# A change to a kernel

A Trainium2 kernel in raw Bass. Each change is traced through the code before it is run; then its result is given, and at the end why.

## The inputs

From the reference program:

~~~python
kernel_name = 'mk_conv_seq_d2_conv_nchw96_r2_13c71b'
~~~

The reference program's inputs, by name, type and shape:

~~~text
x: float32 [16, 48, 32, 32]
L0_conv_fc1_w: float32 [48, 48]
L0_conv_fc1_b: float32 [48]
L0_conv_fc1_s: float32 [48]
L0_conv_fc1_t: float32 [48]
L0_conv_ew: float32 [96, 96]
L0_conv_eb: float32 [96]
L0_conv_es: float32 [96]
L0_conv_et: float32 [96]
L0_conv_fc2_w: float32 [48, 96]
L0_conv_fc2_b: float32 [48]
L0_conv_fc2_s: float32 [48]
L0_conv_fc2_t: float32 [48]
L1_conv_w_f: float32 [192, 96, 3, 3]
L1_conv_b_f: float32 [192]
L1_conv_w_b: float32 [192, 96, 3, 3]
L1_conv_b_b: float32 [192]
L1_conv_w_proj: float32 [48, 96]
L1_conv_gamma: float32 [48]
L1_conv_beta: float32 [48]
~~~

## The kernel

This version passes the check below. Parts that the changes do not touch are left out, as marked.

~~~python
from contextlib import ExitStack
import concourse.bass as bass
from concourse import mybir
F32 = mybir.dt.float32
F32R = mybir.dt.float32r
U16 = mybir.dt.uint16
BF16 = mybir.dt.bfloat16
ALU = mybir.AluOpType
ACT = mybir.ActivationFunctionType
AX_X = mybir.AxisListType.X
P = 128
B, C, H, W = 16, 48, 32, 32
O = 2 * C
WS = 8
NODES = WS * WS
K = 9
KN = K - 1
PAIRS = B // 2
WROWS = H // WS
GROUPS = WROWS * PAIRS
WIN = 2 * (W // WS)
GN = WIN * NODES
HG = GN // 2
CHUNK = 512
CHUNKS = GROUPS * HG // CHUNK
HALF = 64
TOP = HALF + C
# ... lines 28 to 30 left out
SLOT = (W + 1) * B + 2
TAPS = 3
BX = B // 2
NX = BX * W
# ... lines 35 to 38 left out
def build(nc, xs, xrow, w1, ones_sel, col1, jcol, wedge, edge_scale, edge_shift, ident9, w2, col2,
          wl, wp, gb, comb, out):
    y_d = nc.dram_tensor("y_d", [2, 2, C, GROUPS * HG], F32, kind="Internal").ap()
    xn_d = nc.dram_tensor("xn_d", [2, C + 1, GROUPS * HG], F32, kind="Internal").ap()
    idx_d = nc.dram_tensor("idx_d", [GROUPS, WIN, NODES, KN], U16, kind="Internal").ap()
    x1_d = nc.dram_tensor("x1_d", [H, C, B, W], F32, kind="Internal").ap()
    hist_d = nc.dram_tensor("hist_d", [H, 2, C, B, W], F32, kind="Internal").ap()
    with ExitStack() as ctx:
        def sem(name):
            return ctx.enter_context(nc.semaphore(name))
        def sb_in(stack):
            return lambda name, shape, dt: stack.enter_context(nc.sbuf_tensor(name, shape, dt))
        sb = sb_in(ctx)
        with ExitStack() as sx:
            a = sb_in(sx)
# ... lines 54 to 66 stand in the diff
            t1 = a("t1", [P, 2], F32)
            t1_root = a("t1_root", [P, 1], F32)
            y_sq = a("y_sq", [P, 3, CHUNK], F32)
            nrm = a("nrm", [CHUNKS, CHUNK], F32)
            nmax = a("nmax", [CHUNKS, CHUNK], F32)
            nunit = a("nunit", [CHUNKS, CHUNK], F32)
            inv = a("inv", [CHUNKS, CHUNK], F32)
# ... lines 74 to 81 stand in the diff
            we_hi = a("we_hi", [P, 3, O], F32R)
            we_lo = a("we_lo", [P, 3, O], F32R)
            w2_sb = a("w2_sb", [O, C], F32)
            col2_sb = a("col2_sb", [P, 3], F32)
            t2 = a("t2", [P, 2], F32)
            with ExitStack() as s1:
                a = sb_in(s1)
                y_hl = a("y_hl", [P, 2, GN], F32R)
# ... lines 90 to 98 left out
                kl = a("kl", [P, 2, GN], F32)
# ... lines 100 to 109 left out
                minus = a("minus", [P, P], F32R)
                mask_l = a("mask_l", [NODES, 2, NODES], BF16)
                mask_r = a("mask_r", [NODES, Q, NODES], BF16)
        with ExitStack() as s2:
            a = sb_in(s2)
            wp_sb = a("wp_sb", [O, HALF], F32)
            gb_sb = a("gb_sb", [P, 2], F32)
            comb_sb = a("comb_sb", [P, 2, P], F32)
            bst = a("bst", [P, H // 2, 6], F32)
# ... lines 119 to 138 stand in the diff
        p_keys = ctx.enter_context(nc.psum_tensor("p_keys", [P, 512], F32))
        p_out = ctx.enter_context(nc.psum_tensor("p_out", [P, 512], F32))
        p_fc1 = (pz[:, 0], pz[:, 1], pz[:, 2])
        p_nrm = (p_keys, p_out)
        def p_inv(c):
            if c < CHUNKS // 2:
                return p_keys[:, :] if c % 2 else pz[:, 3]
            return pz[:, c % 4]
        p_y = (p_edge[:, 0], p_edge[:, 1])
# ... lines 148 to 160 stand in the diff
        def reg(v, lo, n):
            return slice(v + lo, v + lo + n) if isinstance(v, int) else bass.ds(v + lo, n)
        def later(v, n=1):
            return not isinstance(v, int) or v >= n
        def nth(j, b, k):
            return j * 2 + (b + k), (b + k) % 2, j + (b + k) // 2
        def exists(g):
            return not isinstance(g, int) or 0 <= g < GROUPS
        def turns(engine, turn):
            for b in range(2):
                turn(0, b)
            with engine.Fori(1, GROUPS // 2 - 3) as j:
                for b in range(2):
                    turn(j, b)
            for j in range(GROUPS // 2 - 3, GROUPS // 2):
                for b in range(2):
                    turn(j, b)
        def passed(engine, name):
# ... lines 179 to 194 stand in the diff
            sp.dma_start(col1_sb[:], col1).then_inc(S["consts0"], 16)
            sp.dma_start(sel_sb[:], ones_sel).then_inc(S["sel_here"], 16)
            for s in range(2):
                sp.dma_start(id_raw[HALF * s:HALF * s + HALF], ident9).then_inc(S["own_loaded"], 16)
            for dst, src in ((we_raw, wedge), (we_add, edge_shift)):
                sp.dma_start(dst[0:C], src[0:C]).then_inc(S["consts1"], 16)
                sp.dma_start(dst[C:O + 1], src[HALF:TOP + 1]).then_inc(S["consts1"], 16)
# ... lines 202 to 211 left out
            def store_unit(q):
                sp.wait_ge(S["unit_ready"], q + 1)
                for h in range(2):
                    dst = xn_d[h, C:C + 1].rearrange("o (q c n) -> (o q) c n", q=2, n=CHUNK)[q]
# ... lines 216 to 251 left out
            def store_x1(g, b, n):
                sp.wait_ge(S["x1_sum"], g + 1)
                wr = g // PAIRS
                p = g % PAIRS
                for h in range(2):
                    dst = x1_d[reg(wr * WS, 0, WS), :, reg(p, h * PAIRS, 1)]
# ... lines 258 to 285 left out
            sp.wait_ge(S["xn_stored1"], 32)
# ... lines 287 to 293 left out
            for b in range(4):
                sp.wait_ge(S[f"y_stored{b}"], 32 * (CHUNKS // 4))
# ... lines 296 to 298 left out
            sp.wait_ge(S["xn_stored2"], 32 * (CHUNKS // 2 - 2))
            load_keys(4, 0, 2)
            for c in range(10, CHUNKS):
                store_xn(c)
# ... lines 303 to 348 stand in the diff
                for q, row in ((0, s), (1, s * -1 + (H - 1))):
# ... lines 350 to 365 stand in the diff
            sp.wait_ge(S["x1r_pads"], 1)
            with sp.Fori(0, 2) as j:
                for b in range(2):
                    i = j * 8 + 4 * b
                    sp.dma_start(x1r[0:C, reg(i, 0, 4)], x1_d[reg(i, H // 2, 4)].rearrange("r c b w -> c r (b w)")) \
# ... lines 371 to 386 left out
        def _(pe):
            pe.wait_ge(S["consts0"], 32)
            def norms(c):
                q, at = c // (CHUNKS // 2), c % (CHUNKS // 2)
# ... lines 391 to 400 left out
            def inverse(c):
                q, at = c // (CHUNKS // 2), c % (CHUNKS // 2)
# ... lines 403 to 413 left out
            def keys(g, b, n):
# ... lines 415 to 419 left out
                for w in range(WIN):
                    lo, at = NODES * w, NODES * (w // 2)
                    mm = pe.matmul(p_keys[HALF * (w % 2):HALF * (w % 2) + HALF, at:at + NODES],
# ... lines 423 to 425 left out
            def edges(g, b, n):
# ... lines 427 to 429 left out
                for t in range(Q):
# ... lines 431 to 434 left out
                    mm = pe.matmul(o, lhs, we_lo[0:O + 1, 0:2].rearrange("p a o -> p (a o)"), start=False, stop=True,
                                   skip_group_check=True)
                mm.then_inc(S["edge_mm"], 1)
            def edges_rest(g, b, n):
                pe.wait_ge(S["ab_high"], g + 1)
                for k in range(2):
                    mm = pe.matmul(p_edge[:, k, 0:4 * O], minus[:],
# ... lines 442 to 444 left out
            def own(g, b, n):
# ... lines 446 to 449 left out
                for h in range(2):
# ... lines 451 to 453 left out
                    mm = pe.matmul(o, we_lo[0:O + 1, 2], rhs, start=False, stop=True)
                mm.then_inc(S["self_mm"], 1)
            def gather(g, t, b):
# ... lines 457 to 461 left out
                for n, (part, which, moving) in enumerate(((ab_hi, 1, onehot[:, b, t]), (ab_lo, 1, onehot[:, b, t]),
                                                           (ab_hi, 0, ident[:]), (ab_lo, 0, ident[:]))):
                    for s in range(2):
                        rows = slice(HALF * s, HALF * s + HALF)
                        mm = pe.matmul(pz[0:O, 2 * (t % 2) + s, :], part[rows, b, t, which], moving[rows],
# ... lines 467 to 489 left out
            for c in range(1, CHUNKS):
                chunk(c)
                norms(c - 1)
                if c == 10:
                    pe.wait_ge(S["edge_w"], 2)
                    edges(0, 0, 0)
                if c == 12:
                    pe.wait_ge(S["masks_set"], 7)
# ... lines 498 to 504 left out
            pe.wait_ge(S["xn_done"], CHUNKS // 2)
# ... lines 506 to 510 left out
            for c in range(12, CHUNKS):
                inverse(c)
            own(0, 0, 0)
            keys(3, 1, 1)
# ... lines 515 to 543 stand in the diff
                if later(i, 2):
                    pe.wait_ge(S["y_kept"], i - 1)
                for q in range(2):
# ... lines 547 to 570 stand in the diff
            project(14, 0, 7)
            project(15, 1, 7)
            pe.wait_ge(S["fold"], 1)
            for q in range(2):
                mm = pe.matmul(p_comb[:, 4 * q:4 * q + 2], comb_sb[:, q], mv[:, :], start=True, stop=True)
            mm.then_inc(S["comb_mm"], 1)
        @block.scalar
        def _(act):
            parts = (0, 1, 2, 4, 8, 12, CHUNKS)
# ... lines 580 to 583 left out
            act.activation(t1_root[:], col1_sb[:, 1:2], ACT.Sqrt, scale=0.0).then_inc(S["table_here"], 1)
            def chunk(c):
# ... lines 586 to 588 left out
                act.activation(one_row(x_in, c), p_fc1[c % 3], ACT.Identity, bias=t1[:, 1:2],
                               scale=col1_sb[:, 1:2]).then_inc(S["y_ready"], 1)
                act.activation(y_sq[:, c % 3], p_fc1[c % 3], ACT.Square, bias=t1[:, 1:2],
                               scale=col1_sb[:, 1:2]).then_inc(S["y_sq_ready"], 1)
            def roots(q):
                act.wait_ge(S["nrm_done"], CHUNKS // 2 * (q + 1))
# ... lines 595 to 604 left out
            def ab_low(g, b, n):
                act.wait_ge(S["edge_rest"], g + 1)
                act.activation(ab_lo[:, b].rearrange("p (k q) a o -> p k (q a o)", k=2), p_edge[:, :, 0:4 * O],
                               ACT.Copy).then_inc(S["ab_low"], 1)
# ... lines 609 to 613 left out
            def gelu(g, t):
# ... lines 615 to 617 left out
                act.activation(gel[:, t % 2], pz[0:O, 2 * (t % 2):2 * (t % 2) + 2, :], ACT.Gelu) \
                    .then_inc(S["gelus"], 1)
            def fc2_out(g, b, n):
                act.wait_ge(S["fc2_done"], g + 1)
                if later(g):
                    act.wait_ge(S["x1_sum"], g)
                act.activation(side[HALF:TOP], p_out[HALF:TOP, :], ACT.Identity, bias=t2[HALF:TOP, 1:2],
# ... lines 625 to 631 stand in the diff
                        stage(*nth(j, b, k))
                g = nth(j, b, 0)[0]
                gelu(g, 0)
# ... lines 635 to 652 left out
            act.wait_ge(S["t2_ready"], 2)
            self_gelu(0, 0, 0)
            turns(act, turn)
# ... lines 656 to 707 stand in the diff
                    step(j * 2 + (1 + b), 1 - b)
            step(17, 1)
            step(18, 0)
            step(19, 1, projects=True)
            with act.Fori(1, H // 4 - 2) as j:
                for b in range(2):
                    step(j * 2 + (18 + b), b, projects=True)
# ... lines 715 to 721 left out
            with act.Fori(0, H // 2) as i:
                act.activation(one_row(y_sb, i), one_row(y_sb, i), ACT.Relu, bias=st[:, 7:8],
                               scale=st[:, 5:6]).then_inc(S["relus"], 1)
        @block.gpsimd
        def _(pool):
            pool.memset(y_hl[O:P].bitcast(F32), 1.0).then_inc(S["pads_set"], 1)
# ... lines 728 to 734 left out
            for s in range(2):
                rows = slice(32 * s, 32 * s + 32)
# ... lines 737 to 748 left out
            pool.tensor_tensor(we[0:O + 1, 2], we[0:O + 1, 2], we_add[0:O + 1, 0], ALU.add).then_inc(EP, 1)
            pool.wait_ge(EP, 6)
            pool.tensor_copy(we_hi[0:O + 1], we[0:O + 1]).then_inc(S["edge_w"], 1)
            pool.wait_ge(S["edge_w"], 1)
            pool.tensor_tensor(we_lo[0:O + 1], we[0:O + 1], we_hi[0:O + 1].bitcast(F32), ALU.subtract).then_inc(S["edge_w"], 1)
            pool.wait_ge(S["edge_w"], 2)
            for s in range(2):
                rows = slice(HALF * s, HALF * s + HALF)
                for q in range(2):
                    pool.tensor_scalar(minus[rows, NODES * q:NODES * q + NODES], own[rows, :, q],
                                       -1.0 if s == q else 0.0, 1.0, ALU.mult, ALU.mult).then_inc(S["masks_set"], 1)
                pool.wait_ge(S["masks_set"], 2 * s + 2)
            by_use = own[0:NODES].rearrange("p n k -> p k n")
            pool.tensor_scalar(mask_l[:], by_use[:, 0:2], LOWEST, 1.0, ALU.mult, ALU.mult).then_inc(S["masks_set"], 1)
            pool.tensor_copy(mask_r[:], by_use[:, 0:Q]).then_inc(S["masks_set"], 1)
            pool.wait_ge(S["masks_set"], 6)
            pool.tensor_copy(ident[:].rearrange("p (n k) -> p n k", k=KN), own[:, :, 0:KN]).then_inc(S["masks_set"], 1)
            pool.wait_ge(S["masks_set"], 7)
            def pads():
                pool.wait_ge(S["xn_stored0"], 64)
# ... lines 769 to 784 stand in the diff
                if later(n):
                    pool.wait_ge(S[f"x1_stored{b}"], n * 32)
                pool.tensor_tensor(kl[HALF:TOP, b], side[HALF:TOP], kr[HALF:TOP, b], ALU.add) \
# ... lines 788 to 794 stand in the diff
                    pool.wait_ge(S["topk_done"], nth(j, b, 4)[0])
# ... lines 796 to 808 stand in the diff
            dve.tensor_tensor(t1[:, 0:1], col1_sb[:, 0:1], col1_sb[:, 1:2], ALU.mult).then_inc(S["t1_ready"], 1)
            dve.wait_ge(S["t1_ready"], 1)
            dve.tensor_tensor(t1[:, 1:2], t1[:, 0:1], col1_sb[:, 2:3], ALU.add).then_inc(S["t1_ready"], 1)
# ... lines 812 to 819 left out
            def inverses(q):
                dve.wait_ge(S["nrm_ready"], q + 1)
                dve.tensor_scalar(nmax[:], nrm[:], 1e-12, None, ALU.max).then_inc(S["norm_parts"], 1)
                dve.tensor_scalar(nunit[:], nrm[:], 1e12, 1.0, ALU.mult, ALU.min).then_inc(S["norm_parts"], 1)
# ... lines 824 to 856 left out
            def one_hot(g, b, n, half):
# ... lines 858 to 861 left out
                dve.tensor_scalar(onehot[:, b, 2 * half:2 * half + 2], ib[:, b, 2 * half:2 * half + 2],
                                  jcol_sb[:, 0:1], None, ALU.is_equal).then_inc(S["onehots"], 1)
# ... lines 864 to 867 left out
            def maxima(g, b, n, t):
                dve.wait_ge(S["gelus"], g * 4 + (t + 1))
                if t == 0 and later(g, 2):
                    dve.wait_ge(S["fc2_done"], g - 1)
                dst = hmax[:, b, HG * (t // 2):HG * (t // 2) + HG] \
# ... lines 873 to 898 stand in the diff
                maxima(*now, 0)
                on(1, one_hot, 0)
                on(3, topk, 0)
                maxima(*now, 1)
                on(1, one_hot, 1)
                on(3, topk, 1)
# ... lines 905 to 913 stand in the diff
            dve.tensor_tensor(t2[HALF:TOP, 0:1], col2_sb[HALF:TOP, 0:1], col2_sb[HALF:TOP, 1:2], ALU.mult) \
                .then_inc(S["t2_ready"], 1)
            dve.wait_ge(S["t2_ready"], 1)
            dve.tensor_tensor(t2[HALF:TOP, 1:2], t2[HALF:TOP, 0:1], col2_sb[HALF:TOP, 2:3], ALU.add) \
# ... lines 918 to 932 left out
            dve.wait_ge(S["masks_set"], 7)
            for half in range(2):
                one_hot(0, 0, 0, half)
            for c in range(12, CHUNKS):
                normed(c)
# ... lines 938 to 980 stand in the diff
                for b in range(2):
                    step(j * 2 + (1 + b))
            dve.wait_ge(S["consts2"], 48)
            dve.tensor_scalar(wp_sb[:], wp_sb[:], 0.5, None, ALU.mult).then_inc(S["wp_ready"], 1)
            step(17)
            step(18)
# ... lines 987 to 994 left out
            dve.wait_ge(S["y_stats"], H // 2)
# ... lines 996 to 1013 left out
            with dve.Fori(0, H // 4) as j:
                dve.wait_ge(S["relus"], j * 2 + 2)
                for k in range(2):
                    row = one_row(y_sb, j * 2 + k)[0:TOP]
                    dve.tensor_tensor(row, row, one_row(x1r, j * 2 + k)[0:TOP], ALU.add).then_inc(S["summed"], 1)
def kernel(**inputs):
# ... lines 1020 to 1040 left out
    jcol = (np.arange(P, dtype=np.float32) % NODES).reshape(P, 1)
    ewt = f["L0_conv_ew"].T.reshape(2, C, O)
    wedge = z((P, 2, O), np.float32)
    wedge[0:C] = wedge[HALF:TOP] = ewt.transpose(1, 0, 2)
    wedge[TOP, 0] = f["L0_conv_eb"]
    edge_shift = z((P, 2, O), np.float32)
# ... lines 1047 to 1061 stand in the diff
    comb = z((P, 2, P), np.float32)
    for c in range(HALF):
        for q in range(2):
# ... lines 1065 to 1067 left out
    arrays = dict(xs=xs, xrow=xrow, w1=w1, ones_sel=ones_sel, col1=col1, jcol=jcol, wedge=wedge,
                  edge_scale=f["L0_conv_es"], edge_shift=edge_shift, ident9=ident9, w2=w2, col2=col2,
                  wl=wl, wp=wp, gb=gb, comb=comb)
    arrays = {k: np.ascontiguousarray(v) for k, v in arrays.items()}
    nc = bacc.Bacc("TRN2", target_bir_lowering=False, num_devices=1)
    aps = {k: nc.dram_tensor(k, v.shape, F32, kind="ExternalInput").ap()
# ... lines 1074 to 1079 left out
~~~

## The check

Each version is built for the chip and then run in the instruction-level simulator with its race detector on. The run must end, and the outputs must be finite and agree with the reference within bounds. A version can fail by a data race, a semaphore race, a deadlock, NaN or inf, wrong values, a read of memory that it has not written, or a refusal by the build. The simulator fills memory that was never written with NaN and refuses most reads of bytes that still belong to an earlier tile. The race detector takes semaphore waits and drains, with what follows from them, as order. Queue order serves between TensorE's matmuls and transposes, except in the row-tile case below; on another engine it does not order a compute instruction's write after an earlier compute instruction's read, whatever the distance. It also counts as data races, when nothing orders them, two engines on one PSUM bank and 32-partition quadrant, reads included; two matmuls from different row tiles of one tiling mode into one bank and quadrant; and two Pool instructions in which different Q7 cores both read or both write the same 16 partitions, the cores being counted from each operand's start partition. A wait on an engine's compute instruction covers its earlier compute instructions. Most reads of SBUF or PSUM bytes last written under another tensor's name are refused, padding included.

## Change 1, to the kernel above

~~~diff
--- before.py
+++ after.py
@@ -54,13 +54,9 @@
             a("before_stage_a", [P, H // 4, SLOT], F32)
             x_in = a("x_in", [P, CHUNKS, CHUNK], F32)
             y3 = a("y3", [P, 4, 2, CHUNK], F32R)
-        xh_hi = sb("xh_hi", [P, H, SLOT], F32R)
-        with ExitStack() as sx:
-            before_middle = sb_in(sx)("before_middle", [P, H // 4, SLOT], F32)
-            middle = sb_in(sx)("middle", [P, H // 2, SLOT], F32)
+        xh = sb("xh", [P, H, SLOT], F32R)
         with ExitStack() as sx:
             a = sb_in(sx)
-            a("before_norms", [P, H // 4, SLOT], F32)
             w1_sb = a("w1_sb", [P, P], F32)
             sel_sb = a("sel_sb", [P, CHUNKS, 2 * CHUNKS], F32)
             col1_sb = a("col1_sb", [P, 3], F32)
@@ -74,8 +70,17 @@
             unit = a("unit", [CHUNKS, 2, CHUNK], F32)
             inv_hl = a("inv_hl", [HALF, CHUNK], F32R)
             pick = a("pick", [HALF, CHUNKS, HALF], F32R)
-        x1r = middle[:, :, 0:B * W]
-        xh_lo = sb("xh_lo", [P, H, SLOT], F32R)
+        with ExitStack() as sx:
+            a = sb_in(sx)
+            wl_raw = a("wl_raw", [P, 3, 2, 2, TAPS, TOP], F32)
+            wl_head = a("wl_head", [P, 2, 2, TAPS, TOP], F32R)
+            wl_rest = a("wl_rest", [P, 2, 2, 2, TAPS, TOP], F32R)
+        x1r = sb("x1r", [P, H // 2, B * W], F32)
+        w_xh = sb("w_xh", [P, 2, 2, 2, TAPS, TOP], F32R)
+        w_e = sb("w_e", [P, 2, 2, TAPS, TOP], F32R)
+        ht = sb("ht", [P, 2, SLOT], F32R)
+        he = sb("he", [P, 2, SLOT], F32R)
+        c2 = sb("c2", [P, 2, B * W], F32)
         with ExitStack() as s01:
             a = sb_in(s01)
             jcol_sb = a("jcol_sb", [P, 1], F32)
@@ -119,20 +124,13 @@
             mv = a("mv", [P, 2], F32)
             st = a("st", [P, 8], F32)
             a("past_edge_weights", [P, 240], F32)
-            with ExitStack() as s2w:
-                wl_raw = sb_in(s2w)("wl_raw", [P, 2, 2, TAPS, TOP], F32)
+            tif = a("tif", [P, 2, B * W], F32)
+            tgo = a("tgo", [P, 2, B * W], F32)
+            cu = a("cu", [P, 2, B * W], F32)
+            cv = a("cv", [P, 2, B * W], F32)
+            tc = a("tc", [P, 2, B * W], F32)
+            h2 = a("h2", [P, 2, B * W], F32)
             hp = a("hp", [O, 2, 2, B * W], F32)
-            wl_hi = a("wl_hi", [P, 2, 2, TAPS, TOP], F32R)
-            wl_lo = a("wl_lo", [P, 2, 2, TAPS, TOP], F32R)
-            h2 = a("h2", [C, 2, 2, NX], F32)
-            ti = a("ti", [P, 2, NX], F32)
-            tf = a("tf", [P, 2, NX], F32)
-            tg = a("tg", [P, 2, NX], F32)
-            to = a("to", [P, 2, NX], F32)
-            cu = a("cu", [P, 2, NX], F32)
-            cv = a("cv", [P, 2, NX], F32)
-            c2 = a("c2", [P, 2, NX], F32)
-            tc = a("tc", [P, 2, NX], F32)
             y_sb = a("y_sb", [P, H // 2, B * W], F32)
         pz = ctx.enter_context(nc.psum_tensor("pz", [P, 4, 512], F32))
         p_edge = ctx.enter_context(nc.psum_tensor("p_edge", [P, 2, 512], F32))
@@ -148,13 +146,14 @@
         p_comb = p_keys
         names = """consts0 sel_here consts1 x_in0 x_in1 x_in2 x_in3 x_in4 x_in5 t1_ready table_here fc1_done y_ready y_sq_ready nrm_done
             y_hi_ready y_split y_stored0 y_stored1 y_stored2 y_stored3 nrm_ready norm_parts nrows_ready unit_ready pick_set t2_ready inv_mm xn_done
-            xn_stored0 xn_stored1 xn_stored2 xn_stored3 zeros_set rows_set pads_set own_loaded edge_parts edge_w masks_set
+            xn_stored0 xn_stored1 xn_stored2 xn_stored3 zeros_set pads_set own_loaded edge_parts edge_w masks_set
             y_loaded0 y_loaded1 x_loaded0 x_loaded1 xres_loaded0 xres_loaded1 keys_done
             topk_parts topk_done idx_stored0 idx_stored1 idx_here onehots edge_mm edge_rest ab_high ab_low
             self_mm self_gel z_done gelus maxed self_maxed fc2_done z2_ready x1_sum x1_hi x1_split
             x1_stored0 x1_stored1 sp_passed dve_passed
-            wl_loaded wl_scaled wl_split scan_init gates tanh_if tanh_go cells cell_parts tanh_c
-            h2_ready h_hi h_lo hist0 hist1 consts2 wp_ready hp_loaded0 hp_loaded1 y_mm y_kept y_stats
+            wl_loaded wl_scaled wl_split wl_moved scan_init gates tanh_if tanh_go cells cell_parts tanh_c
+            pool_passed x_twin00 x_twin01 x_twin10 x_twin11 x_third0 x_third1
+            h2_ready h_edge h_top h_lo hist0 hist1 consts2 wp_ready hp_loaded0 hp_loaded1 y_mm y_kept y_stats
             fold comb_mm stat x1r_pads x1r_loaded relus summed outs""".split()
         S = {n: sem(n) for n in names}
         block = ctx.enter_context(nc.Block())
@@ -179,16 +178,16 @@
             engine.sem_inc(S[name], 1)
         def one_row(t, i):
             return t[:, reg(i, 0, 1)].rearrange("p o n -> p (o n)")
-        def slots(t, g):
+        def slots(first, g):
             wr, p = g // PAIRS, g % PAIRS
-            return t[HALF:TOP, reg(wr * WS, 0, WS), 0:(W + 1) * B] \
+            return xh[first:first + C, reg(wr * WS, 0, WS), 0:(W + 1) * B] \
                 .rearrange("c r (h n) -> c h r n", h=2)[:, :, :, reg(p * (W + 1), 1, W)]
         def by_row(t):
             return t.rearrange("c (h r w) -> c h r w", h=2, w=W)
-        def h_rows(t, row, x):
-            at = (W + 1) * BX * x + 1
-            return t[0:C, reg(row, 0, 1), at:at + (W + 1) * BX] \
-                .rearrange("p o (b w) -> p (o b) w", w=W + 1)[:, :, 0:W]
+        def h_slots(t, first, d):
+            return t[first:first + C, d, 1:1 + (W + 1) * B].rearrange("p (b w) -> p b w", w=W + 1)[:, :, 0:W]
+        def row_of(s, d):
+            return s if d == 0 else s * -1 + (H - 1)
         @block.sync
         def _(sp):
             sp.dma_start(w1_sb[:], w1).then_inc(S["consts0"], 16)
@@ -303,46 +302,58 @@
             load_y(2, 0, 1)
             store_idx(2, 0, 1)
             spread_idx(2, 0, 1)
-            def fill_rows():
-                sp.wait_ge(S["xn_stored3"], 32 * (CHUNKS // 2 + 1))
-                sp.wait_ge(S["zeros_set"], 4)
-                ones = y_hl[O:O + 16].rearrange("p b n -> p (b n)")[:, 0:SLOT].rearrange("p (o n) -> p o n", o=1)
-                sp.dma_start(xh_hi[C:HALF].bitcast(F32), ones.bitcast(F32).to_broadcast([HALF - C, H, SLOT])) \
-                    .then_inc(S["rows_set"], 16)
-                zeros = minus[C:HALF, NODES:P].rearrange("p (o n) -> p o n", o=1).bitcast(F32)
-                sp.wait_ge(S["masks_set"], 7)
-                sp.dma_start(xh_lo[C:HALF].rearrange("p r n -> p (r n)").rearrange("p (o n) -> p o n", n=NODES)
-                             .bitcast(F32), zeros.to_broadcast([HALF - C, H * SLOT // NODES, NODES])) \
-                    .then_inc(S["rows_set"], 16)
             def load_scan_weights():
-                sp.wait_ge(S["self_mm"], GROUPS)
-                sp.wait_ge(S["onehots"], 2 * GROUPS)
                 sp.dma_start(wl_raw[:], wl).then_inc(S["wl_loaded"], 16)
+            def move_scan_weights():
+                sp.wait_ge(S["wl_split"], 4)
+                for k, first, n in ((0, C, HALF - C), (0, TOP, P - TOP), (1, C + 1, 1), (1, TOP, P - TOP)):
+                    sp.dma_start(w_xh[first:first + n, k].bitcast(F32), wl_rest[first:first + n, k].bitcast(F32)) \
+                        .then_inc(S["wl_moved"], 16)
+            def load_twins(s, d, b):
+                row = row_of(s, d)
+                for first, src in ((C, HALF), (TOP, HALF + 16)):
+                    sp.dma_start(xh[first:first + 16, reg(row, 0, 1), 0:SLOT - 1].bitcast(F32),
+                                 xh[src:src + 16, reg(row, 0, 1), 0:SLOT - 1].bitcast(F32)) \
+                        .then_inc(S[f"x_twin{d}{b}"], 16)
+            def load_third(s, d):
+                if later(s):
+                    sp.wait_ge(S["gates"], s * 4 + (2 * d - 2))
+                src = xh[HALF + 32:TOP, reg(row_of(s, d), 0, 1), 0:SLOT - 1].rearrange("p o n -> p (o n)")
+                sp.dma_start(ht[TOP:P, d, 0:SLOT - 1].bitcast(F32), src.bitcast(F32)) \
+                    .then_inc(S[f"x_third{d}"], 16)
             def turn(j, b):
-                if isinstance(j, int) and nth(j, b, 0)[0] == GROUPS - 1:
+                if isinstance(j, int) and nth(j, b, 0)[0] == GROUPS - 6:
                     load_scan_weights()
-                if isinstance(j, int) and nth(j, b, 0)[0] == 1:
-                    fill_rows()
+                if isinstance(j, int) and nth(j, b, 0)[0] == GROUPS - 2:
+                    for s in range(2):
+                        load_twins(s, 0, s)
+                    sp.wait_ge(S["pads_set"], 9)
+                    load_third(0, 0)
                 for k, stage in ((3, load_y), (0, load_xres), (3, store_idx), (-2, store_x1), (5, load_keys),
                                  (3, spread_idx)):
                     if exists(nth(j, b, k)[0]):
                         stage(*nth(j, b, k))
             turns(sp, turn)
             store_x1(GROUPS - 2, 0, GROUPS // 2 - 1)
+            move_scan_weights()
+            sp.wait_ge(S["x1_hi"], GROUPS)
+            for s in range(2):
+                load_twins(s, 1, s)
+            load_third(0, 1)
             store_x1(GROUPS - 1, 1, GROUPS // 2 - 1)
             for b in range(2):
                 sp.wait_ge(S[f"x1_stored{b}"], 32 * (GROUPS // 2))
+            sp.wait_ge(S["x1_split"], GROUPS)
             sp.dma_start(wp_sb[:], wp).then_inc(S["consts2"], 16)
             sp.dma_start(gb_sb[:], gb).then_inc(S["consts2"], 16)
             sp.dma_start(comb_sb[:], comb).then_inc(S["consts2"], 16)
-            def store_h(s, x):
-                sp.wait_ge(S["h2_ready"], s * 4 + (2 * x + 2))
-                for d, row in ((0, s), (1, s * -1 + (H - 1))):
-                    dst = hist_d[reg(row, 0, 1), d, :, BX * x:BX * x + BX].rearrange("o c b w -> (o c) (b w)")
-                    sp.dma_start(dst, h2[:, x, d]).then_inc(S[f"hist{x}"], 16)
+            def store_h(s, d):
+                sp.wait_ge(S["h2_ready"], s * 2 + (d + 1))
+                dst = hist_d[reg(row_of(s, d), 0, 1), d].rearrange("o c b w -> (o c) (b w)")
+                sp.dma_start(dst, h2[0:C, d]).then_inc(S[f"hist{d}"], 16)
             def load_h(s, b):
-                for x in range(2):
-                    sp.wait_ge(S[f"hist{x}"], s * 32 + 32)
+                for d in range(2):
+                    sp.wait_ge(S[f"hist{d}"], s * 16 + 16)
                     passed(sp, "sp_passed")
                 if later(s, H // 2 + 2):
                     sp.wait_ge(S["y_mm"], s - (H // 2 + 1))
@@ -350,16 +361,24 @@
                     sp.dma_start(hp[:, b, q], hist_d[reg(row, 0, 1)].rearrange("o d c b w -> (o d c) (b w)")) \
                         .then_inc(S[f"hp_loaded{b}"], 16)
             def step(s, b):
-                for x in range(2):
-                    store_h(s, x)
+                for d in range(2):
+                    if not isinstance(s, int) or s + 1 < H:
+                        load_third(s + 1, d)
+                    if isinstance(s, int) and s + 2 < H // 2:
+                        load_twins(s + 2, d, b)
+                    store_h(s, d)
                 if later(s, H // 2 + 1):
                     load_h(s - 1, 1 - b)
             step(0, 0)
-            with sp.Fori(0, H // 4) as j:
+            with sp.Fori(0, H // 4 - 2) as j:
                 for b in range(2):
-                    for x in range(2):
-                        store_h(j * 2 + (1 + b), x)
-            step(17, 1)
+                    s = j * 2 + (1 + b)
+                    for d in range(2):
+                        load_third(s + 1, d)
+                        load_twins(s + 2, d, 1 - b)
+                        store_h(s, d)
+            for s in range(13, 18):
+                step(s, s % 2)
             with sp.Fori(0, H // 4 - 4) as j:
                 for b in range(2):
                     step(j * 2 + (18 + b), b)
@@ -515,29 +534,36 @@
             pe.wait_ge(S["xn_done"], CHUNKS)
             turns(pe, turn)
             fc2(GROUPS - 1, 1, GROUPS // 2 - 1)
-            pe.wait_ge(S["x1_split"], GROUPS)
-            pe.wait_ge(S["zeros_set"], 8)
-            pe.wait_ge(S["rows_set"], 32)
-            pe.wait_ge(S["wl_split"], 2)
-            def gates(s, x):
+            def x_part(s, d, b, n=None):
+                if later(s):
+                    pe.wait_ge(S["tanh_if"], s * 2 + (d - 1))
+                if n is not None:
+                    pe.wait_ge(S[f"x_twin{d}{b}"], n * 32 + 32)
                 for m in range(2):
-                    if later(s):
-                        pe.wait_ge(S["tanh_go" if m else "tanh_if"], s * 8 + (4 * x - 4))
-                    for d in range(2):
-                        if m == 0 and later(s):
-                            pe.wait_ge(S["h_hi"], s * 4 + (2 * x + d - 3))
-                        row = s if d == 0 else s * -1 + (H - 1)
-                        o = pz[0:TOP, 2 * x + m, NX * d:NX * d + NX]
-                        n = 0
-                        for src, wgt in ((xh_hi, wl_hi), (xh_hi, wl_lo), (xh_lo, wl_hi)):
-                            if n == 6 and m == 0 and later(s):
-                                pe.wait_ge(S["h_lo"], s * 4 + (2 * x + d - 3))
-                            for t in range(TAPS):
-                                at = (W + 1) * BX * x + t
-                                rhs = src[0:TOP, reg(row, 0, 1), at:at + (W + 1) * BX] \
-                                    .rearrange("p o (b w) -> p (o b) w", w=W + 1)[:, :, 0:W]
-                                mm = pe.matmul(o, wgt[0:TOP, d, m, t], rhs, start=(n == 0), stop=(n == 8))
-                                n += 1
+                    if m and later(s):
+                        pe.wait_ge(S["tanh_go"], s * 2 + (d - 1))
+                    for t in range(TAPS):
+                        rhs = xh[:, reg(row_of(s, d), 0, 1), t:t + (W + 1) * B] \
+                            .rearrange("p o (b w) -> p (o b) w", w=W + 1)[:, :, 0:W]
+                        pe.matmul(pz[0:TOP, 2 * d + m, :], w_xh[:, 0, d, m, t], rhs, start=(t == 0), stop=False)
+            def h_part(s, d):
+                if later(s):
+                    pe.wait_ge(S["h_top"], s * 2 + (d - 1))
+                    pe.wait_ge(S["h_edge"], s * 2 + (d - 1))
+                def moving(t, rows, k):
+                    return t[rows, d, k:k + (W + 1) * B].rearrange("p (b w) -> p b w", w=W + 1)[:, :, 0:W]
+                for t in range(TAPS):
+                    for m, src in ((0, ht), (1, he)):
+                        rows = slice(HALF * m, HALF * m + C)
+                        pe.matmul(pz[0:TOP, 2 * d + m, :], w_e[rows, d, m, t], moving(src, rows, t),
+                                  start=False, stop=False)
+                if later(s):
+                    pe.wait_ge(S["h_lo"], s * 2 + (d - 1))
+                pe.wait_ge(S[f"x_third{d}"], s * 16 + 16)
+                for m in range(2):
+                    for t in range(TAPS):
+                        mm = pe.matmul(pz[0:TOP, 2 * d + m, :], w_xh[:, 1, d, m, t], moving(ht, slice(0, P), t),
+                                       start=False, stop=(t == TAPS - 1))
                     mm.then_inc(S["gates"], 1)
             def project(i, b, n):
                 pe.wait_ge(S[f"hp_loaded{b}"], n * 32 + 32)
@@ -547,24 +573,44 @@
                     mm = pe.matmul(p_y[b][HALF * q:HALF * q + HALF, :], wp_sb[:, :], hp[:, b, q],
                                    start=True, stop=True)
                 mm.then_inc(S["y_mm"], 1)
-            def step(s, b):
-                for x in range(2):
-                    gates(s, x)
+            def step(s, b, n=None):
+                h_part(s, 0)
+                x_part(s, 1, b, n)
+                h_part(s, 1)
+                if s + 1 < H:
+                    x_part(s + 1, 0, 1 - b)
                 if later(s, H // 2 + 2):
                     project(s - (H // 2 + 2), b, (s - (H // 2 + 2)) // 2)
-            step(0, 0)
-            with pe.Fori(0, H // 4) as j:
+            pe.wait_ge(S["gelus"], 4 * GROUPS)
+            pe.wait_ge(S["wl_split"], 4)
+            pe.wait_ge(S["wl_moved"], 64)
+            pe.wait_ge(S["zeros_set"], 2)
+            x_part(0, 0, 0, 0)
+            h_part(0, 0)
+            pe.wait_ge(S["x1_split"], GROUPS)
+            x_part(0, 1, 0, 0)
+            h_part(0, 1)
+            x_part(1, 0, 1, 0)
+            with pe.Fori(0, H // 4 - 1) as j:
                 for b in range(2):
-                    for x in range(2):
-                        gates(j * 2 + (1 + b), x)
+                    s = j * 2 + (1 + b)
+                    h_part(s, 0)
+                    x_part(s, 1, 1 - b, j + b)
+                    h_part(s, 1)
+                    x_part(s + 1, 0, b, j + 1)
+            step(15, 1, 7)
+            step(16, 0)
             step(17, 1)
             pe.wait_ge(S["wp_ready"], 1)
             step(18, 0)
             step(19, 1)
             with pe.Fori(1, H // 4 - 2) as j:
                 for b in range(2):
-                    for x in range(2):
-                        gates(j * 2 + (18 + b), x)
+                    s = j * 2 + (18 + b)
+                    h_part(s, 0)
+                    x_part(s, 1, b)
+                    h_part(s, 1)
+                    x_part(s + 1, 0, 1 - b)
                     project(j * 2 + b, b, j)
             step(30, 0)
             step(31, 1)
@@ -625,7 +671,7 @@
                                scale=col2_sb[HALF:TOP, 1:2]).then_inc(S["z2_ready"], 1)
             def x1_high(g, b, n):
                 act.wait_ge(S["x1_sum"], g + 1)
-                act.activation(slots(xh_hi, g), by_row(kl[HALF:TOP, b]), ACT.Copy).then_inc(S["x1_hi"], 1)
+                act.activation(slots(HALF, g), by_row(kl[HALF:TOP, b]), ACT.Copy).then_inc(S["x1_hi"], 1)
             def turn(j, b):
                 def on(k, stage):
                     if exists(nth(j, b, k)[0]):
@@ -656,52 +702,41 @@
             x1_high(GROUPS - 2, 0, GROUPS // 2 - 1)
             fc2_out(GROUPS - 1, 1, GROUPS // 2 - 1)
             x1_high(GROUPS - 1, 1, GROUPS // 2 - 1)
-            act.wait_ge(S["scan_init"], 4)
-            def tanh_gate(s, x, m, d, dst, at):
-                act.activation(dst[HALF * d:HALF * d + C, x],
-                               pz[at:at + C, 2 * x + m, NX * d:NX * d + NX], ACT.Tanh) \
-                    .then_inc(S["tanh_go" if m else "tanh_if"], 1)
-            def gate_i(s, x):
-                act.wait_ge(S["gates"], s * 4 + (2 * x + 1))
+            def tanh_i_f(s, d):
+                act.wait_ge(S["gates"], s * 4 + (2 * d + 1))
                 if later(s):
-                    act.wait_ge(S["cell_parts"], s * 2 + (x - 1))
-                for d in range(2):
-                    tanh_gate(s, x, 0, d, ti, 0)
-            def gate_f(s, x):
-                for d in range(2):
-                    tanh_gate(s, x, 0, d, tf, HALF)
-            def gates_g_o(s, x):
-                act.wait_ge(S["gates"], s * 4 + (2 * x + 2))
+                    act.wait_ge(S["cell_parts"], s * 2 + (d - 1))
+                act.activation(tif[0:TOP, d], pz[0:TOP, 2 * d, :], ACT.Tanh).then_inc(S["tanh_if"], 1)
+            def tanh_g_o(s, d):
+                act.wait_ge(S["gates"], s * 4 + (2 * d + 2))
                 if later(s):
-                    act.wait_ge(S["h2_ready"], s * 4 + (2 * x - 2))
-                for d in range(2):
-                    tanh_gate(s, x, 1, d, tg, 0)
-                for d in range(2):
-                    tanh_gate(s, x, 1, d, to, HALF)
+                    act.wait_ge(S["h2_ready"], s * 2 + (d - 1))
+                act.activation(tgo[0:TOP, d], pz[0:TOP, 2 * d + 1, :], ACT.Tanh).then_inc(S["tanh_go"], 1)
+            def tanh_cell(s, d):
+                act.wait_ge(S["cells"], s * 2 + (d + 1))
+                act.activation(tc[HALF:TOP, d], c2[HALF:TOP, d], ACT.Tanh, scale=0.5).then_inc(S["tanh_c"], 1)
+            def h_edge(s, d):
+                act.wait_ge(S["h2_ready"], s * 2 + (d + 1))
+                act.activation(h_slots(he, HALF, d), h2[0:C, d].rearrange("p (b w) -> p b w", w=W), ACT.Copy) \
+                    .then_inc(S["h_edge"], 1)
             def keep(i, b):
                 act.wait_ge(S["y_mm"], i + 1)
                 act.activation(one_row(y_sb, i), p_y[b], ACT.Copy).then_inc(S["y_kept"], 1)
             def step(s, b, projects=False):
-                for x in range(2):
-                    gates_g_o(s, x)
-                    act.wait_ge(S["cells"], s * 2 + (x + 1))
-                    act.activation(tc[0:TOP, x], c2[0:TOP, x], ACT.Tanh, scale=0.5).then_inc(S["tanh_c"], 1)
-                    more = x == 0 or not (isinstance(s, int) and s == H - 1)
-                    following = (s, 1) if x == 0 else (s + 1, 0)
-                    if more:
-                        gate_i(*following)
-                    for d, row in ((0, s + 1), (1, s * -1 + (H - 2))):
-                        if isinstance(s, int) and s == H - 1:
-                            break
-                        act.wait_ge(S["h2_ready"], s * 4 + (2 * x + d + 1))
-                        act.activation(h_rows(xh_hi, row, x), h2[:, x, d].rearrange("p (b w) -> p b w", w=W),
-                                       ACT.Copy).then_inc(S["h_hi"], 1)
-                    if more:
-                        gate_f(*following)
-                    if x == 0 and projects:
+                for d in range(2):
+                    tanh_g_o(s, d)
+                    if d == 0 and later(s):
+                        h_edge(s - 1, 1)
+                    if d == 1 and (not isinstance(s, int) or s + 1 < H):
+                        h_edge(s, 0)
+                    tanh_cell(s, d)
+                    if d == 0:
+                        tanh_i_f(s, 1)
+                    elif not isinstance(s, int) or s + 1 < H:
+                        tanh_i_f(s + 1, 0)
+                    if d == 0 and projects:
                         keep(s - (H // 2 + 3), 1 - b)
-            gate_i(0, 0)
-            gate_f(0, 0)
+            tanh_i_f(0, 0)
             step(0, 0)
             with act.Fori(0, H // 4) as j:
                 for b in range(2):
@@ -769,16 +804,42 @@
                 pool.wait_ge(S["xn_stored1"], 32)
                 pool.wait_ge(S["xn_stored2"], 32 * (CHUNKS // 2 - 2))
                 pool.wait_ge(S["xn_stored3"], 32 * (CHUNKS // 2 + 1))
-                n = 0
-                for part in (slice(0, HALF), slice(HALF, P)):
-                    for t in (xh_hi, xh_lo):
-                        pool.memset(t[part, :, 0:(W + 1) * B + 1:W + 1].bitcast(F32), 0.0).then_inc(S["zeros_set"], 1)
-                        n += 1
-                    pool.wait_ge(S["zeros_set"], n)
-                for t in (xh_hi, xh_lo):
-                    for row in (0, H - 1):
-                        pool.memset(t[0:C, row].bitcast(F32), 0.0).then_inc(S["zeros_set"], 1)
-                pool.wait_ge(S["zeros_set"], 8)
+                for n, part in enumerate((slice(0, HALF), slice(HALF, P))):
+                    pool.memset(xh[part, :, 0:(W + 1) * B + 1:W + 1].bitcast(F32), 0.0).then_inc(S["zeros_set"], 1)
+                    pool.wait_ge(S["zeros_set"], n + 1)
+            def scan_state():
+                for k, (t, rows, v) in enumerate(((ht, slice(32, HALF), 1.0), (ht, slice(0, C), 0.0),
+                                                  (ht, slice(HALF, TOP), 0.0), (he, slice(HALF, TOP), 0.0))):
+                    pool.memset(t[rows].bitcast(F32), v).then_inc(S["pads_set"], 1)
+                    pool.wait_ge(S["pads_set"], 5 + k)
+                pool.memset(c2[HALF:P], 0.0).then_inc(S["pads_set"], 1)
+                pool.wait_ge(S["pads_set"], 9)
+            def scan_weights(part):
+                def scaled(ap, n):
+                    pool.tensor_scalar(ap, ap, 0.5, 1.0, ALU.mult, ALU.mult).then_inc(S["wl_scaled"], 1)
+                    pool.wait_ge(S["wl_scaled"], n)
+                pool.wait_ge(S["x1_sum"], GROUPS - 5 + part)
+                if part == 0:
+                    pool.wait_ge(S["wl_loaded"], 16)
+                    for k in range(3):
+                        scaled(wl_raw[:, k, :, 0], 2 * k + 1)
+                        scaled(wl_raw[:, k, :, 1, :, HALF:TOP], 2 * k + 2)
+                elif part == 1:
+                    scaled(wl_raw[0:C, 1], 7)
+                    scaled(wl_raw[HALF:TOP, 1], 8)
+                    scaled(wl_raw[:, 2], 9)
+                elif part == 2:
+                    pool.tensor_copy(wl_head[:], wl_raw[:, 2]).then_inc(S["wl_split"], 1)
+                    pool.tensor_copy(w_xh[:], wl_raw[:, 0:2]).then_inc(S["wl_split"], 1)
+                    pool.wait_ge(S["wl_split"], 2)
+                elif part == 3:
+                    pool.tensor_tensor(w_e[:], wl_raw[:, 2], wl_head[:].bitcast(F32), ALU.subtract) \
+                        .then_inc(S["wl_split"], 1)
+                    pool.wait_ge(S["wl_split"], 3)
+                else:
+                    pool.tensor_tensor(wl_rest[:], wl_raw[:, 0:2], w_xh[:].bitcast(F32), ALU.subtract) \
+                        .then_inc(S["wl_split"], 1)
+                    pool.wait_ge(S["wl_split"], 4)
             def residual(g, b, n):
                 pool.wait_ge(S["z2_ready"], g + 1)
                 pool.wait_ge(S[f"xres_loaded{b}"], n * 16 + 16)
@@ -788,7 +849,7 @@
                     .then_inc(S["x1_sum"], 1)
             def x1_low(g, b, n):
                 pool.wait_ge(S["x1_hi"], g + 1)
-                pool.tensor_tensor(slots(xh_lo, g), by_row(kl[HALF:TOP, b]), slots(xh_hi, g).bitcast(F32),
+                pool.tensor_tensor(slots(0, g), by_row(kl[HALF:TOP, b]), slots(HALF, g).bitcast(F32),
                                    ALU.subtract).then_inc(S["x1_split"], 1)
             def turn(j, b):
                 if exists(nth(j, b, 3)[0]):
@@ -796,13 +857,31 @@
                 for k, stage in ((-2, x1_low), (-1, residual)):
                     if exists(nth(j, b, k)[0]):
                         stage(*nth(j, b, k))
+                if isinstance(j, int) and GROUPS - 5 <= nth(j, b, 0)[0]:
+                    scan_weights(nth(j, b, 0)[0] - (GROUPS - 5))
+            scan_state()
             pads()
             turns(pool, turn)
             x1_low(GROUPS - 2, 0, GROUPS // 2 - 1)
             residual(GROUPS - 1, 1, GROUPS // 2 - 1)
             x1_low(GROUPS - 1, 1, GROUPS // 2 - 1)
-            pool.wait_ge(S["gates"], 4 * (3 * H // 4 + 1))
+            def h_parts(s, d):
+                pool.wait_ge(S["h2_ready"], s * 2 + (d + 1))
+                passed(pool, "pool_passed")
+                pool.tensor_copy(h_slots(ht, 0, d), h2[0:C, d].rearrange("p (b w) -> p b w", w=W)) \
+                    .then_inc(S["h_top"], 1)
+                pool.wait_ge(S["h_top"], s * 2 + (d + 1))
+                pool.tensor_tensor(h_slots(ht, HALF, d), h2[0:C, d].rearrange("p (b w) -> p b w", w=W),
+                                   h_slots(ht, 0, d).bitcast(F32), ALU.subtract).then_inc(S["h_lo"], 1)
+            for d in range(2):
+                h_parts(0, d)
+            pool.wait_ge(S["wl_moved"], 64)
             pool.memset(x1r[32:HALF], 0.0).then_inc(S["x1r_pads"], 1)
+            pool.wait_ge(S["x1r_pads"], 1)
+            with pool.Fori(0, H // 2 - 1) as j:
+                for b in range(2):
+                    for d in range(2):
+                        h_parts(j * 2 + (1 + b), d)
         @block.vector
         def _(dve):
             dve.wait_ge(S["consts0"], 32)
@@ -873,26 +952,8 @@
                     .rearrange("p (r w c) -> p w r c", r=WS, c=WS)[:, 2 * (t % 2):2 * (t % 2) + 2]
                 dve.tensor_reduce(dst, gel[:, t % 2].rearrange("p w (r c k) -> p w r c k", r=WS, k=KN),
                                   AX_X, ALU.max).then_inc(S["maxed"], 1)
-            def scan_weights(part):
-                if part == 0:
-                    dve.wait_ge(S["wl_loaded"], 16)
-                    n = 0
-                    for aps in ([wl_raw[:, d, 0] for d in range(2)],
-                                [wl_raw[:, d, 1, :, HALF:TOP] for d in range(2)],
-                                [wl_raw[0:C, d] for d in range(2)]):
-                        for ap in aps:
-                            dve.tensor_scalar(ap, ap, 0.5, None, ALU.mult).then_inc(S["wl_scaled"], 1)
-                            n += 1
-                        dve.wait_ge(S["wl_scaled"], n)
-                elif part == 1:
-                    dve.tensor_copy(wl_hi[:], wl_raw[:]).then_inc(S["wl_split"], 1)
-                else:
-                    dve.wait_ge(S["wl_split"], 1)
-                    dve.tensor_tensor(wl_lo[:], wl_raw[:], wl_hi[:].bitcast(F32), ALU.subtract) \
-                        .then_inc(S["wl_split"], 1)
             def turn(j, b):
                 now = nth(j, b, 0)
-                last = not exists(nth(j, b, 1)[0])
                 def on(k, stage, *part):
                     if exists(nth(j, b, k)[0]):
                         stage(*nth(j, b, k), *part)
@@ -905,9 +966,6 @@
                 maxima(*now, 2)
                 maxima(*now, 3)
                 self_max(*now)
-                if last:
-                    for part in range(3):
-                        scan_weights(part)
             for c in range(10):
                 chunk(c)
             dve.wait_ge(S["consts1"], 8 * 16)
@@ -938,43 +996,33 @@
             for part in range(2):
                 topk(2, 0, 1, part)
             turns(dve, turn)
-            for b in range(2):
-                dve.wait_ge(S[f"x1_stored{b}"], 32 * (GROUPS // 2))
-            dve.wait_ge(S["x1_split"], GROUPS)
-            for t in (ti, tf, tg, c2):
-                dve.memset(t[:], 0.0).then_inc(S["scan_init"], 1)
-            dve.wait_ge(S["scan_init"], 4)
-            def cell(s, x, last=False):
-                dve.wait_ge(S["tanh_if"], s * 8 + (4 * x + 4))
+            def cell(s, d):
+                dve.wait_ge(S["tanh_if"], s * 2 + (d + 1))
                 if later(s):
-                    dve.wait_ge(S["cells"], s * 2 + (x - 1))
-                dve.scalar_tensor_tensor(cu[0:TOP, x], tf[0:TOP, x], 1.0, c2[0:TOP, x], ALU.add, ALU.mult)
-                dve.wait_ge(S["tanh_go"], s * 8 + (4 * x + 2))
-                dve.scalar_tensor_tensor(cv[0:TOP, x], ti[0:TOP, x], 1.0, tg[0:TOP, x], ALU.add, ALU.mult) \
+                    dve.wait_ge(S["cells"], s * 2 + (d - 1))
+                else:
+                    dve.wait_ge(S["pads_set"], 9)
+                dve.scalar_tensor_tensor(cu[HALF:TOP, d], tif[HALF:TOP, d], 1.0, c2[HALF:TOP, d], ALU.add, ALU.mult)
+                dve.wait_ge(S["tanh_go"], s * 2 + (d + 1))
+                dve.scalar_tensor_tensor(cv[HALF:TOP, d], tif[0:C, d], 1.0, tgo[0:C, d], ALU.add, ALU.mult) \
                     .then_inc(S["cell_parts"], 1)
-                dve.wait_ge(S["cell_parts"], s * 2 + (x + 1))
-                dve.scalar_tensor_tensor(c2[0:TOP, x], cu[0:TOP, x], 0.5, cv[0:TOP, x], ALU.mult, ALU.add) \
+                dve.wait_ge(S["cell_parts"], s * 2 + (d + 1))
+                dve.scalar_tensor_tensor(c2[HALF:TOP, d], cu[HALF:TOP, d], 0.5, cv[HALF:TOP, d], ALU.mult, ALU.add) \
                     .then_inc(S["cells"], 1)
-                dve.wait_ge(S["tanh_c"], s * 2 + (x + 1))
+                dve.wait_ge(S["tanh_c"], s * 2 + (d + 1))
                 if later(s):
-                    dve.wait_ge(S[f"hist{x}"], s * 32)
-                for d in range(2):
-                    at = HALF * d
-                    dve.scalar_tensor_tensor(h2[:, x, d], to[at:at + C, x], 1.0, tc[at:at + C, x],
-                                             ALU.add, ALU.mult).then_inc(S["h2_ready"], 1)
-                if last:
-                    return
-                for d, row in ((0, s + 1), (1, s * -1 + (H - 2))):
-                    dve.wait_ge(S["h_hi"], s * 4 + (2 * x + d + 1))
-                    dve.tensor_tensor(h_rows(xh_lo, row, x), h2[:, x, d].rearrange("p (b w) -> p b w", w=W),
-                                      h_rows(xh_hi, row, x).bitcast(F32), ALU.subtract).then_inc(S["h_lo"], 1)
+                    dve.wait_ge(S[f"hist{d}"], s * 16)
+                    dve.wait_ge(S["h_edge"], s * 2 + (d - 1))
+                    dve.wait_ge(S["h_lo"], s * 2 + (d - 1))
+                dve.scalar_tensor_tensor(h2[0:C, d], tgo[HALF:TOP, d], 1.0, tc[HALF:TOP, d], ALU.add, ALU.mult) \
+                    .then_inc(S["h2_ready"], 1)
             def stats(i):
                 dve.wait_ge(S["y_kept"], i + 1)
                 dve.bn_stats(one_row(bst, i), one_row(y_sb, i)).then_inc(S["y_stats"], 1)
             def step(s, projects=False):
-                for x in range(2):
-                    cell(s, x, last=isinstance(s, int) and s == H - 1)
-                    if x == 1 and projects:
+                for d in range(2):
+                    cell(s, d)
+                    if d == 1 and projects:
                         stats(s - (H // 2 + 3))
             step(0)
             with dve.Fori(0, H // 4) as j:
@@ -1047,15 +1095,20 @@
     edge_shift[TOP, 0] = f["L0_conv_et"]
     ident9 = np.repeat(np.eye(NODES, dtype=np.float32), K, axis=1)
     w2 = np.ascontiguousarray(f["L0_conv_fc2_w"].T)
-    wl = z((P, 2, 2, TAPS, TOP), np.float32)
+    wl = z((P, 3, 2, 2, TAPS, TOP), np.float32)
     for d, (wn, bn) in enumerate((("L1_conv_w_f", "L1_conv_b_f"), ("L1_conv_w_b", "L1_conv_b_b"))):
         mid = f[wn][:, :, 1, :].reshape(4, C, 2, C, TAPS)
         for gate in range(4):
             m, at = gate // 2, HALF * (gate % 2)
-            t = mid[gate].transpose(1, 2, 3, 0)
-            wl[HALF:TOP, d, m, :, at:at + C] = t[0]
-            wl[0:C, d, m, :, at:at + C] = t[1]
-            wl[C, d, m, 1, at:at + C] = f[bn].reshape(4, C)[gate]
+            wx, wh = mid[gate].transpose(1, 2, 3, 0)
+            cols = slice(at, at + C)
+            wl[0:C, 0, d, m, :, cols] = wl[HALF:TOP, 0, d, m, :, cols] = wx
+            wl[C:HALF, 0, d, m, :, cols] = wx[0:16]
+            wl[TOP:P, 0, d, m, :, cols] = wx[16:32]
+            wl[TOP:P, 1, d, m, :, cols] = wx[32:48]
+            for k in (1, 2):
+                wl[0:C, k, d, m, :, cols] = wl[HALF:TOP, k, d, m, :, cols] = wh
+            wl[C:C + 2, 1, d, m, 1, cols] = f[bn].reshape(4, C)[gate]
     wp = z((O, HALF), np.float32)
     wp[:, 0:C] = f["L1_conv_w_proj"].T
     gb = halves(np.stack([f["L1_conv_gamma"], f["L1_conv_beta"]], 1))
~~~

### Trace

1. The hunks in order.
   - Allocations: `xh` replaces `xh_hi`. `wl_raw`, `wl_head` and `wl_rest` share a base with the norm buffers and `x1r`. After `x1r` come `w_xh`, `w_e`, `ht`, `he`, `c2`.
   - Stage s2: full-width `tif tgo cu cv tc h2`.
   - Names: `wl_moved`, `x_twin*`, `x_third*`, `h_edge`, `h_top`, `pool_passed`; `rows_set` and `h_hi` go.
   - SP: `fill_rows` goes; twin, third and weight moves appear; `hist{d}` counts 16 per step.
   - PE: `gates` becomes `x_part` and `h_part` in banks 2d+m.
   - ACT: joint tanh plus `h_edge`. Pool: `scan_state`, `scan_weights`, `h_parts`. DVE: `cell` per direction; `scan_init` and its x1 waits go. Host: `wl` has three layers.

2. Space. `xh` is 32·530·4 = 67840 bytes, as before. The three weight temporaries take 16128+5376+10752 = 32256, inside `x1r`'s 32768. The norm buffers sum to about 27.2 KB, also inside. From `w_xh` to `c2` is 28736, so s01 starts at 61504 against 67840 before. The early `scan_state` memsets touch no norm buffer.

3. Does `load_scan_weights` overwrite live norm buffers? It runs at g = 26. SP has by then waited on `x1_sum`, which follows Pool, `z2_ready` on ACT and `fc2_done` on PE, all after the norm phase. Pool's `pads` waited for the stored xn. Ordered.

4. Pool core rule. `residual` uses `kl[HALF:TOP]` with cores counted from partition 64; `scaled(wl_raw[:, k...])` uses all 128, so partitions 64..111 change cores. At turn g, `residual` does g−1, so `x1_sum` reaches g; `pool.wait_ge(S["x1_sum"], GROUPS - 5 + part)` is g as well. That wait covers the earlier instructions, and every part ends in its own wait. `ht[32:HALF]` against `ht[0:C]` is separated by `pads_set`. Before `x1r[32:HALF]`, the copies to 0..47 were waited through `h_top`; the last subtract writes 64..111.

5. `pads_set` values 5..8 assume four earlier increments; one is printed and the others are in lines left out. This cannot be checked.

6. Weights. Layer 0 has wx at 0:C against the low part (`slots(0, g)`) and at HALF:TOP against the high part; rows C:HALF and TOP:P get `wl_rest` through the moves, against the twins x[0:16] and x[16:32]. The last third sits in `ht[TOP:P]` with layer 1. Rows C and C+1 carry bias high and rest against ones. Scaling halves layers 0–2 for i, f and o, then only the h rows of layer 1 and all of layer 2; bias is left out of this second halving. `wl_split` reaches 4, `wl_moved` 4·16 = 64. The algebra closes: c2 = 2c, h2 = 2h.

7. Padding. `h_slots` writes 1+33b+w. Tap 2 reads up to 2+495+31 = 528. Twins and thirds copy 0..528, and the `ht`, `he` memsets cover the whole slot. No unwritten byte is read.

8. Twin counts. Could two loads share one semaphore in flight? `load_twins(s+2,d,b)` follows `load_third(s+1,d)`, which waits gates ≥ 4s+2d+2, the end of `h_part(s,d)`, later than PE's wait for twin s. PE loop: j=0, b=0, s=1: `x_part(1,1,1,0)`, `x_part(2,0,0,1)`; j=6, b=1, s=14: `x_part(14,1,0,7)`, `x_part(15,0,1,7)`; then `step(15, 1, 7)`. Step 16 reads row 16, twinned as d=1, s=15 and already waited for. SP loads through s=15 at s=13.

9. First gates before all x1 work is done: `x_part(0,0)` reads row 0. Its low part is from groups 0..7, and `wl_split` ≥ 4 is later on Pool than `x1_low(29)`, which also waited `x1_hi`. Row 31 waits `x1_split` GROUPS, and its twins wait `x1_hi` GROUPS. `gelus` 4·GROUPS frees `pz`.

10. PSUM. `x_part` starts bank 2d+m with 128 rows; then K=48 matmuls at row 0 go to bank 2d and at row 64 to bank 2d+1, so the two row tiles of that mode never share a bank. The full-height matmuls to the same bank belong to another mode. Output is 0:TOP each time, so the bits stay consistent. The overwrite at s+1 waits `tanh_if` ≥ 2s+d+1 and `tanh_go` likewise.

11. Recurrence. `h_top`, `h_edge` and `h_lo` for (s,d) are 2s+d+1; PE waits 2s+d−1, that of s−1. ACT order is h_edge(s−1,1) in d=0 and h_edge(s,0) in d=1, so counts ascend. `tanh_i_f(s,1)` needs `h_part(s,1)`, which needs h_edge(s−1,1), issued just before: no cycle. At s=31 DVE needs `h_lo` 62; Pool does s = 0..30, 62 in all. ACT gives h_edge(30,1) in step 31.

12. Writes after reads. Pool's next `ht[0:C,d]` write follows its own subtract, since DVE waits `h_lo` before `h2`. `h2` waits `hist`, `h_edge` and `h_lo`. `tif` waits `cell_parts`, `tgo` waits `h2_ready`. `cu` and `cv` wait `cells`. The DVE inputs pair at 64/64 or 0/0, as the Trainium skill's VectorE page asks of two SBUF inputs.

13. s2 over s01 without `x1_stored`. `kl[HALF:TOP]` is still read by `store_x1` when `cu`, `cv`, `tc` begin. `y_hl` ends near 6688 and the new tensors `tif` to `h2` span 2720..27296. The old `wl_hi` and `wl_lo` were written at 10912..21664 in DVE's last turn, before those stores, so `kl` was not there; the 2816-byte gap below is too small for `kl`'s 4096. Only `tc` d=1 above 21664 lies on those partitions, since `h2` uses 0:C. The lines placing `kl` are left out; nothing printed shows a collision.

14. `x1r` pads wait `wl_moved`; SP's `x1r` load waits `x1r_pads`. The last SP steps are left out; `step` guards an integer s+1 < H.

15. No fault follows from the printed lines. The riskiest new access is the s2 state, should it overlay `kl`, bounded by the old writes of step 13, beside the cross-core Pool writes closed by the `x1_sum` wait. The forecast is a pass, with a race on hidden overlays the main alternative.

Verdict before the run: it passes the check (chance of passing: 73 in 100).

### Result

The version passed the check.

## Why change 1 passed

A near version read memory that it had not written, or went out of bounds:

~~~text
RuntimeError: Attempt to read data for sbuf tensor xh (id: 9) accessed memory that's partially uninitialized
~~~

From that version to this one (the hunks that bear on the fault; 7 others are left out):

~~~diff
--- before.py
+++ after.py
@@ -313,11 +313,12 @@
                 row = row_of(s, d)
                 for first, src in ((C, HALF), (TOP, HALF + 16)):
-                    sp.dma_start(xh[first:first + 16, reg(row, 0, 1)].bitcast(F32), xh[src:src + 16, reg(row, 0, 1)].bitcast(F32)) \
+                    sp.dma_start(xh[first:first + 16, reg(row, 0, 1), 0:SLOT - 1].bitcast(F32),
+                                 xh[src:src + 16, reg(row, 0, 1), 0:SLOT - 1].bitcast(F32)) \
                         .then_inc(S[f"x_twin{d}{b}"], 16)
             def load_third(s, d):
                 if later(s):
                     sp.wait_ge(S["gates"], s * 4 + (2 * d - 2))
-                src = xh[HALF + 32:TOP, reg(row_of(s, d), 0, 1)].rearrange("p o n -> p (o n)")
-                sp.dma_start(ht[TOP:P, d].bitcast(F32), src.bitcast(F32)) \
+                src = xh[HALF + 32:TOP, reg(row_of(s, d), 0, 1), 0:SLOT - 1].rearrange("p o n -> p (o n)")
+                sp.dma_start(ht[TOP:P, d, 0:SLOT - 1].bitcast(F32), src.bitcast(F32)) \
                     .then_inc(S[f"x_third{d}"], 16)
             def turn(j, b):
~~~

The easiest place to break was the last column of a row slot. `SLOT = (W + 1) * B + 2` is 530, so columns run 0 to 529. In `xh` the data go through `slots` into each image's 32 columns. The pads memset on `0:(W + 1) * B + 1:W + 1` writes 0, 33, ..., 528. Together they fill 0 to 528, and no printed line first writes 529.

The taps do not need it: the last read is 2 + 15·33 + 31 = 528.

The near version's `load_twins` and `load_third` copied whole rows, 530 columns, so column 529 was a source. Its message names `xh` as "partially uninitialized". It does not name the instruction. A twin copy is likely, since `load_twins(s, 0, s)` is issued before the first `load_third`. Here both copies stop at `0:SLOT - 1`, which is exactly 0 to 528.

The deciding rule is the check's: no read of memory that was never written. The sizes come from the code. The stray column feeds no printed matmul, so it would likely not change results on a chip (not run).

The limit to `s + 2 < H // 2` also loads each row's twins once: d=0 takes rows 0 to 15, d=1 rows 31 to 16. The message does not test that part.

The trace in hindsight. The forecast was right. Step 7 decided it: "Twins and thirds copy 0..528" and taps end at 528, both correct on recount. It did not say that column 529 is unwritten, nor trace the pads memset that fills 528; the final step ranked the `kl` overlay as riskiest instead. Step 5 (four earlier `pads_set` increments), step 13 (where `kl` lies) and step 14 (the last SP steps) rested on left-out lines. The pass settles these for the simulator: the counts are met, and no race or stale read over `kl` was reported.

To carry over. When a change adds whole-row copies of a padded buffer, compare the columns that data writes and pad memsets fill with the columns the copy reads, down to the last element, even if no later tap uses it.
